# A change to a kernel

A Trainium2 kernel in raw Bass for eight cores. Each change is traced through the code before it is run; then its result is given, and at the end why.

## The inputs

From the reference program:

~~~python
kernel_name = 'mk_flamingo_gated_d4_seqx_r8_6dfb48'
~~~

The reference program's inputs, by name, type and shape, before any split over the cores:

~~~text
x: float32 [4, 512, 128]
ctx_1024: float32 [4, 77, 128]
mask_Bx1xSxS2_if1: int32 [4, 1, 512, 77]
mask_BxS2_bk0: bool [4, 77]
g_xattn: float32 [4]
g_ffn: float32 [4]
L0_xattn_qkv_w: float32 [384, 128]
L0_xattn_qkv_b: float32 [384]
L0_xattn_sa_out_w: float32 [128, 128]
L0_xattn_sa_out_b: float32 [128]
L0_xattn_in_proj_w: float32 [384, 128]
L0_xattn_in_proj_b: float32 [384]
L0_xattn_mha_out_w: float32 [128, 128]
L0_xattn_mha_out_b: float32 [128]
L0_xattn_lin1_w: float32 [512, 128]
L0_xattn_lin1_b: float32 [512]
L0_xattn_lin2_w: float32 [128, 512]
L0_xattn_lin2_b: float32 [128]
L0_xattn_ln1_g: float32 [128]
L0_xattn_ln1_b: float32 [128]
L0_xattn_ln2_g: float32 [128]
L0_xattn_ln2_b: float32 [128]
L0_xattn_ln3_g: float32 [128]
L0_xattn_ln3_b: float32 [128]
L0_ffn_gate_w: float32 [16, 128]
L0_ffn_gate_b: float32 [16]
L0_ffn_We1: float32 [16, 128, 64]
L0_ffn_be1: float32 [16, 64]
L0_ffn_We2: float32 [16, 64, 128]
L0_ffn_be2: float32 [16, 128]
L0_ffn_We3: float32 [16, 128, 64]
L0_ffn_be3: float32 [16, 64]
L0_ffn_ws1: float32 [128, 128]
L0_ffn_bs1: float32 [128]
L0_ffn_ws2: float32 [128, 128]
L0_ffn_bs2: float32 [128]
L0_ffn_ws3: float32 [128, 128]
L0_ffn_bs3: float32 [128]
L1_xattn_Wv: float32 [8, 8]
L1_xattn_Wk: float32 [8, 8]
L1_xattn_Wq: float32 [8, 8]
L1_xattn_Wo: float32 [128, 128]
L1_xattn_bo: float32 [128]
L1_ffn_gate_w: float32 [8, 128]
L1_ffn_gate_b: float32 [8]
L1_ffn_W1: float32 [8, 128, 512]
L1_ffn_b1: float32 [8, 512]
L1_ffn_W2: float32 [8, 512, 128]
L1_ffn_b2: float32 [8, 128]
L2_xattn_ln_x_w: float32 [128]
L2_xattn_ln_x_b: float32 [128]
L2_xattn_ln_l_w: float32 [128]
L2_xattn_ln_l_b: float32 [128]
L2_xattn_Wq: float32 [128, 512]
L2_xattn_Wkv: float32 [128, 1024]
L2_xattn_q_scale: float32 [64]
L2_xattn_k_scale: float32 [64]
L2_xattn_Wo: float32 [512, 128]
L2_xattn_ln_o_w: float32 [128]
L2_xattn_ln_o_b: float32 [128]
L2_ffn_gate_w: float32 [8, 128]
L2_ffn_expert_bias: float32 [8]
L2_ffn_w1: float32 [8, 128, 352]
L2_ffn_w2: float32 [8, 352, 128]
L2_ffn_w3: float32 [8, 128, 352]
L3_xattn_Wq1: float32 [128, 128]
L3_xattn_Wk1: float32 [128, 128]
L3_xattn_Wv1: float32 [128, 128]
L3_xattn_Wq2: float32 [128, 128]
L3_xattn_Wk2: float32 [128, 128]
L3_xattn_Wv2: float32 [128, 128]
L3_xattn_fc1_w: float32 [128, 128]
L3_xattn_fc1_b: float32 [128]
L3_xattn_fc2_w: float32 [128, 128]
L3_xattn_fc2_b: float32 [128]
L3_xattn_ln1_g: float32 [128]
L3_xattn_ln1_b: float32 [128]
L3_xattn_ln2_g: float32 [128]
L3_xattn_ln2_b: float32 [128]
L3_xattn_ln3_g: float32 [128]
L3_xattn_ln3_b: float32 [128]
L3_ffn_W_fc: float32 [512, 128]
L3_ffn_b_fc: float32 [512]
L3_ffn_A_fc: float32 [16, 128]
L3_ffn_B_fc: float32 [512, 16]
L3_ffn_W_proj: float32 [128, 512]
L3_ffn_b_proj: float32 [128]
L3_ffn_A_proj: float32 [16, 512]
L3_ffn_B_proj: float32 [128, 16]
~~~

## The kernel

This version passes the check below. Parts that the changes do not touch are left out, as marked.

~~~python
from contextlib import ExitStack
import concourse.bass as bass
from concourse import mybir
F32 = mybir.dt.float32
I32 = mybir.dt.int32
U8 = mybir.dt.uint8
U16 = mybir.dt.uint16
BF16 = mybir.dt.bfloat16
ALU = mybir.AluOpType
ACT = mybir.ActivationFunctionType
AX = mybir.AxisListType
P = 128
B, T, S2 = 4, 512, 77
NT = T // P
HALF = T // 2
CORES = 8
J = 2
OWN, OTHER = 0, 1
PAIR, ALONE = (OWN, OTHER), (OWN,)
# ... lines 20 to 26 stand in the diff
          + [f"l2_q{c}" for c in range(4)] + [f"l2_k{c}" for c in range(4)] + [f"l2_v{c}" for c in range(4)]
          + [f"l2_o{c}" for c in range(4)]
          + ["l3_q1", "l3_k1", "l3_v1", "l3_q2", "l3_k2", "l3_v2", "l3_f1", "l3_f2"]
# ... lines 30 to 39 left out
PAIR_NORMS = ["l0_in", "l0_1", "l0_2", "l0_3", "l0_moe", "l1_in", "l1_moe"]
# ... lines 41 to 49 left out
class Order:
    def __init__(self, *pair, own=()):
        self.pair, self.own = list(pair), list(own)
    def __call__(self, name, j=J - 1):
# ... lines 54 to 59 stand in the diff
    def tag(self, ins):
        ins.then_inc(self.s, 1)
        self.n += 1
    def settle(self):
        if self.n:
            self.eng.wait_ge(self.s, self.n)
    def link(self, ins):
        self.tag(ins)
        self.settle()
def flamingo_kernel(nc, x, ctx_t, ctx_k, attn_mask, key_mask, earlier, half, gates, blocks, cols, rows, consts, picks, own_values,
                    gate16, be2, l1_gate, l2_gate, We1, We2, We3, W1, W2, w1, w2, w3, A_fc, B_fc, A_proj, B_proj, out):
    with ExitStack() as ctx:
# ... lines 72 to 76 left out
        def sem(name):
            if name not in semaphores:
                semaphores[name] = ctx.enter_context(nc.semaphore(name))
            return semaphores[name]
        psum = ctx.enter_context(nc.psum_tensor("psum", [P, 8, 512], F32))
        def bank(j, k):
            return psum[:, 4 * j + k, :]
# ... lines 84 to 91 left out
        be2_sb = sb("be2_sb", [3 * 16, P])
        we1_sb = sb("we1_sb", [P, 16, 64])
        we3_sb = sb("we3_sb", [P, 16, 64])
        we2_sb = sb("we2_sb", [P, 8, P])
# ... lines 96 to 106 left out
        gated_bias = sb("gated_bias", [P, 2])
        lora_sb = sb("lora_sb", [16, 2, 512 + P])
        def blk(name):
            return blocks_sb[:, BLOCKS.index(name), :]
        def col(name):
            i = COLS.index(name)
            return cols_sb[:, i:i + 1]
# ... lines 114 to 121 left out
        def pair_pick(p):
            return picks_sb[0:48, P + 8 + p * P:P + 8 + (p + 1) * P].bitcast(BF16)
        XT = [sb(f"XT{j}", [P, T]) for j in range(J)]
        FA = [sb(f"FA{j}", [P, T]) for j in range(J)]
        FB = [sb(f"FB{j}", [P, T]) for j in range(J)]
        FC = [sb(f"FC{j}", [P, T]) for j in range(J)]
# ... lines 128 to 135 left out
        used = [0]
        def take(n, rows_=P):
            a = arena[0:rows_, used[0]:used[0] + n]
            used[0] += n
            assert used[0] <= 15104, used[0]
            return a
# ... lines 142 to 147 left out
        loaded_l0_moe = sem("loaded_l0_moe")
# ... lines 149 to 159 left out
        ROUNDS = [(0, 1), (B - 1, B - 2)]
# ... lines 161 to 181 left out
            nc.vector.tensor_copy(blk("l1_q"), psum[:, 1, 0:P]).then_inc(folded, 1)
# ... lines 183 to 195 left out
        def stages_of(r):
            LAST = r == len(ROUNDS) - 1
            def rsem(name):
                return sem(f"{name}_{r}")
# ... lines 200 to 227 left out
            def pe_keep_warm(dst, n):
                for _ in range(n):
                    nc.tensor.matmul(dst, picks_sb[:, 0:P].bitcast(BF16), picks_sb[:, 0:T].bitcast(BF16),
                                     start=True, stop=True)
            def pe_norm_in(pe, name, j, src, warm=None):
                for t in range(norm_tiles(name)):
                    last = nc.tensor.transpose(norm_bank(name, j, 3)[:, t * P:(t + 1) * P], src[:, t * P:(t + 1) * P], ident)
                last.then_inc(norm_in, 1)
                if j == lanes_of(name)[-1]:
                    if warm is None:
                        warm = PAIR_WARM if name in PAIR_NORMS else OWN_WARM if name in OWN_NORMS else HALF_WARM
                    pe_keep_warm(bank(j, 2) if name in PAIR_NORMS else psum[:, 2, :], warm)
            def pe_norm_out(pe, name, j):
                if in_attention(name, j):
                    pe.wait_ge(norm_xn, norm_tile(name, j, NT - 1))
                for t in range(norm_tiles(name)):
                    pe.wait_ge(norm_xn, norm_tile(name, j, t))
                    last = nc.tensor.transpose(norm_bank(name, j, 2)[:, t * P:(t + 1) * P], XN[j][:, t, :], ident)
                last.then_inc(norm_out, 1)
            def dve_norm_stats(dve, ch, name, j):
# ... lines 248 to 261 left out
            def dve_norm_scale(dve, name, j):
                dve.wait_ge(norm_rstd, norm(name, j))
                for t in range(norm_tiles(name)):
                    nc.vector.tensor_scalar(XN[j][:, t, :], norm_bank(name, j, 3)[:, t * P:(t + 1) * P],
                                            mv[j][:, t, 0:1], rstd[j][:, t:t + 1],
                                            ALU.subtract, ALU.mult).then_inc(norm_xn, 1)
            def dve_norm(dve, ch, name):
                for j in lanes_of(name):
                    dve_norm_stats(dve, ch, name, j)
                for j in lanes_of(name):
                    dve_norm_scale(dve, name, j)
# ... lines 273 to 278 left out
            def act_norm(act, name, buf, g=None, b=None, lanes=None):
                for j in lanes or lanes_of(name):
                    act.wait_ge(norm_out, norm(name, j))
                    dst = buf[j][:, :] if name in PAIR_NORMS else buf[OWN][:, tokens(j)]
                    src = norm_bank(name, j, 2)
                    if g is None:
                        ins = nc.scalar.activation(dst, src, ACT.Identity)
                    else:
                        ins = nc.scalar.activation(dst, src, ACT.Identity, bias=col(b), scale=col(g))
                    ins.then_inc(norm_T, 1)
# ... lines 289 to 295 left out
            att_scores = rsem("att_scores")
            att_centred = rsem("att_centred")
            att_exps = rsem("att_exps")
            att_inv = rsem("att_inv")
            att_normed = rsem("att_normed")
# ... lines 301 to 306 stand in the diff
            FLAT = HU * S2
            CHUNKS = -(-FLAT // P)
            GROUP = 32
            UNITS_OF = {"l0": 2, "l1": 4}
            HEAD_DIM = {"l0": 16, "l1": 8}
            att_units = {"l0": [(j, t, 0) for j in range(J) for t in range(NT)],
                         "l1": [(j, 2 * tp + s, h) for j in range(J) for tp in range(NT // 2) for h in range(2)
                                for s in range(2)]}
            att_base = {"l0": 0, "l1": len(att_units["l0"])}
            used[0] = 0
            RING = 4
            weights = [take(CHUNKS * P) for _ in range(RING)]
            weights_t = [take(CHUNKS * 2 * P).rearrange("p (c q) -> p c q", q=2 * P) for _ in range(4)]
            k_feat = [take(S2) for _ in range(J)]
            row_max = [take(HU) for _ in range(RING)]
            row_sum = [take(HU) for _ in range(RING)]
            row_inv = [take(HU) for _ in range(RING)]
            ATT_END = used[0]
# ... lines 325 to 332 stand in the diff
                return psum[:, 4 * j:4 * j + 2, :].rearrange("p b n -> p (b n)")[:, 4 * P - P:4 * P + 4 * P]
            def pe_keys_values(j, keys, values):
                nc.tensor.matmul(bank(j, 0)[:, 0:S2], keys, ctxT[j][:, :], start=True, stop=True)
                for c in range(CHUNKS):
                    last = nc.tensor.matmul(flat_values(j)[:, c * P:(c + 1) * P], ctx_flat[j][:, c * P:(c + 1) * P],
                                            values, start=True, stop=True)
                return last
# ... lines 340 to 342 left out
            def group_parts(layer, group):
                wide = GROUP // HEAD_DIM[layer] * S2
                half, g = (0, group) if layer == "l0" else divmod(group, 2)
                return half, range(g * wide // P, ((g + 1) * wide - 1) // P + 1)
            def score_banks(u):
# ... lines 348 to 355 stand in the diff
                units, base, ub = att_units[layer], att_base[layer], UNITS_OF[layer]
                def scores(n):
                    j, t, half = units[n]
                    u = base + n
                    if layer == "l0" and n == len(units) // J:
                        pe.wait_ge(l0_act, l0_a("q", 1))
                    if n >= 2:
                        pe.wait_ge(att_centred, u - 1)
                    for q in range(2):
                        h = half * HU + 4 * q
                        dst = psum[:, 2 * (u % 2) + q, 0:4 * S2]
                        if layer == "l1":
                            nc.tensor.matmul(dst, picks_sb[:, 0:P].bitcast(BF16),
                                             blocked[j][:, t * S2:(t + 1) * S2].unsqueeze(1).to_broadcast([P, 4, S2]),
                                             start=True, stop=False)
# ... lines 371 to 398 stand in the diff
                pe.wait_ge(att_padded, 1 if layer == "l0" else 2)
                for n in range(len(units)):
# ... lines 401 to 411 stand in the diff
                    u = base + n
                    act.wait_ge(att_centred, u + 1)
                    w = weights[u % RING][:, 0:FLAT]
# ... lines 415 to 418 left out
                for n in range(1, RING - 1):
                    exps(n)
                for n in range(len(units)):
# ... lines 422 to 432 stand in the diff
                units, base = att_units[layer], att_base[layer]
                def centre(n):
                    j, t, half = units[n]
                    u = base + n
                    w, m = weights[u % RING][:, 0:FLAT], row_max[u % RING]
                    s = score_banks(u)
                    dve.wait_ge(att_scores, u + 1)
                    if n >= RING:
                        dve.wait_ge(att_turned, u - RING + 1)
                    ch.link(nc.vector.tensor_reduce(m.rearrange("p (b h) -> p b h", b=2), s, AX.X, ALU.max))
                    nc.vector.tensor_tensor(by_bank(w), s, m.rearrange("p (b h) -> p b h", b=2).unsqueeze(3)
                                            .to_broadcast([P, 2, 4, S2]), ALU.subtract).then_inc(att_centred, 1)
# ... lines 445 to 447 left out
                for n in range(len(units)):
                    u = base + n
                    if n + 2 < len(units):
                        centre(n + 2)
# ... lines 452 to 466 stand in the diff
                        .then_inc(att_normed, 1)
                    if u - att_base[layer] in meanwhile:
                        meanwhile[u - att_base[layer]]()
            def att_halves(layer):
                return att_base[layer] + len(att_units[layer])
# ... lines 472 to 478 stand in the diff
            l0_d = Order("r1", "kv", "r2", "r3")
            used[0] = 0
            hidden = [take(4 * T) for _ in range(J)]
            def l0_attn_pe(pe):
# ... lines 483 to 500 left out
                for j in range(J):
                    pe_keys_values(j, blk("l0_k"), blk("l0_mv")).then_inc(l0_prod, 1)
                for j in range(J):
                    pe_norm_out(pe, "l0_1", j)
                for j in range(J):
                    pe.wait_ge(norm_T, norm("l0_1", j))
                    nc.tensor.matmul(bank(j, 3), blk("l0_q"), FA[j][:, :], start=True, stop=True).then_inc(l0_prod, 1)
                pe.wait_ge(l0_act, l0_a("q", 0))
                pe.wait_ge(l0_dve, l0_d("kv", 0))
                att_pe(pe, "l0", FB, lambda: pe.wait_ge(l0_dve, l0_d("kv", 1)))
                for j in range(J):
                    pe.wait_ge(l0_act, l0_a("ca", j))
                    nc.tensor.matmul(bank(j, 2), blk("l0_mo"), FC[j][:, :], start=True, stop=True).then_inc(l0_prod, 1)
                for j in range(J):
                    pe.wait_ge(l0_dve, l0_d("r2", j))
# ... lines 516 to 537 stand in the diff
                    act.wait_ge(l0_prod, l0_p("kv", j))
                    nc.scalar.activation(k_feat[j], bank(j, 0)[:, 0:S2], ACT.Identity, bias=col("l0_bk"))\
                        .then_inc(l0_act, 1)
                act_norm(act, "l0_1", FA, "ln1_g", "ln1_b")
                for j in range(J):
                    act.wait_ge(l0_prod, l0_p("q", j))
                    nc.scalar.activation(FB[j][:, :], bank(j, 3), ACT.Identity, bias=col("l0_bq")).then_inc(l0_act, 1)
                att_act(act, "l0", 0.25)
                for j in range(J):
                    act.wait_ge(att_pv, att_halves("l0"))
                    nc.scalar.activation(FC[j][:, :], psum[:, 6 + j, :], ACT.Identity, bias=col("l0_bmv")).then_inc(l0_act, 1)
                act_norm(act, "l0_2", FA, "ln2_g", "ln2_b")
                for j in range(J):
                    act.wait_ge(l0_prod, l0_p("up", j))
                    for c in range(4):
                        last = nc.scalar.activation(hidden[j][:, c * T:(c + 1) * T], bank(j, c), ACT.Relu,
                                                    bias=col(f"l0_bup{c}"))
                    last.then_inc(l0_act, 1)
                act_norm(act, "l0_3", FA, "ln3_g", "ln3_b")
            def l0_attn_dve(dve, ch):
# ... lines 558 to 569 left out
                for j in range(J):
                    dve.wait_ge(l0_prod, l0_p("sa", j))
# ... lines 572 to 574 left out
                def keys_values(j):
                    dve.wait_ge(l0_act, l0_a("k", j))
# ... lines 577 to 582 left out
                att_dve(dve, ch, "l0", lambda: keys_values(1))
                for j in range(J):
                    dve.wait_ge(l0_prod, l0_p("mo", j))
# ... lines 586 to 600 stand in the diff
                for j in range(J):
                    nc.gpsimd.memset(ctx_flat[j][:, FLAT:], 0.0)
                    nc.gpsimd.tensor_copy(by_head(ctx_flat[j][:, 0:FLAT]),
                                          ctxT[j][:, :].unsqueeze(1).to_broadcast([P, HU, S2])).then_inc(ctx_flat_made, 1)
# ... lines 605 to 608 left out
            route_e = rsem("route_e")
            route_x = rsem("route_x")
            route = Order("l0", own=("l1", "l2"))
# ... lines 612 to 626 left out
            def route_exp(act, name, n, js=PAIR):
                act.wait_ge(route_e, route(name, js[-1]))
                l = every(js, both_logit)[:, :, 0:n]
                nc.scalar.activation(l, l, ACT.Exp).then_inc(route_x, len(js))
# ... lines 631 to 672 left out
            def turned(dst, n):
                return dst.bitcast(BF16)[0:3 * n, 0:T]
            def pe_turn_combine(pe, dst, j, n):
                for t in range(NT):
                    i = (j * NT + t) * 3 * n
                    last = nc.tensor.transpose(turned(dst, n)[:, t * P:(t + 1) * P], both_parts[:, i:i + 3 * n],
# ... lines 679 to 783 stand in the diff
                sc, s16 = both_score[:, :, :], both_score[:, :, :].rearrange("p t (g i) -> p (t g) i", i=4)
                ch.link(nc.vector.tensor_tensor(sc, both_logit[:, :, :],
                                                rows_sb[:, 0:16].unsqueeze(1).to_broadcast([P, JT, 16]), ALU.add))
# ... lines 787 to 797 left out
                ch.link(nc.vector.tensor_tensor(group_a, group_a, group_b, ALU.add))
                ch.link(nc.vector.tensor_scalar(group_a, group_a, 1.0, -LOW, ALU.subtract, ALU.mult))
# ... lines 800 to 829 stand in the diff
            l1_a = Order("k", "ca")
            l1_dve = rsem("l1_dve")
            l1_keys = rsem("l1_keys")
            def l1_head_keys(eng, j):
                return eng.tensor_tensor(k_heads[j].rearrange("p (h s) -> p h s", s=S2),
                                         k_feat[j].unsqueeze(1).to_broadcast([P, 16, S2]),
                                         const("heads8").unsqueeze(2).to_broadcast([P, 16, S2]), ALU.mult)
            def l1_out_bank(j):
                return psum[:, 4, :] if LAST and j == OTHER else bank(j, 2) if not LAST else psum[:, 6, :]
            def l1_out_pe(pe, j):
                pe.wait_ge(l1_act, l1_a("ca", j))
                nc.tensor.matmul(l1_out_bank(j), blk("l1_o"), FC[j][:, :], start=True, stop=True).then_inc(l1_prod, 1)
            def l1_heads_act(act, j):
                act.wait_ge(att_pv, att_base["l1"] + len(att_units["l1"]) // J * (j + 1))
                nc.scalar.activation(FC[j][:, :], psum[:, 6 + j, :], ACT.Copy).then_inc(l1_act, 1)
            def l1_add_dve(dve, j):
                dve.wait_ge(l1_prod, l1_p("o", j))
                nc.vector.scalar_tensor_tensor(XT[j][:, :], l1_out_bank(j), tg_sb[:, 1:2], XT[j][:, :],
                                               ALU.mult, ALU.add).then_inc(x_new, 1)
            def l1_attn_pe(pe):
                for j in range(J):
                    pe.wait_ge(x_new, x_blk("l0_moe", j))
                    pe_norm_in(pe, "l1_in", j, XT[j][:, :], warm=12)
                    if j == 0:
                        pe_keys_values(1, blk("l1_q"), blk("l1_v")).then_inc(l1_prod, 1)
                def normed(j):
                    pe_norm_out(pe, "l1_in", j)
                    if j == 0:
# ... lines 858 to 866 stand in the diff
                    for j in range(J):
                        l1_out_pe(pe, j)
# ... lines 869 to 874 left out
            def l1_attn_act(act):
                for j in range(J):
                    act.wait_ge(l1_prod, l1_p("kv", j))
                    nc.scalar.activation(k_feat[j], bank(j, 0)[:, 0:S2], ACT.Copy).then_inc(l1_act, 1)
# ... lines 879 to 881 left out
                if LAST:
                    l1_heads_act(act, OTHER)
                    act_norm(act, "l1_moe", FA, lanes=(OWN,))
                else:
                    for j in range(J):
                        l1_heads_act(act, j)
# ... lines 888 to 910 stand in the diff
                att_pool(pool, "l1", {13: lambda: pool_norm(pool, "l1_moe", (OWN,))} if LAST else {})
            E8 = 8
            EARLY = 7
            l1m_prod = rsem("l1m_prod")
            l1m_p = Order("gate", own=("count", "turn"))
            l1m_route = rsem("l1m_route")
# ... lines 917 to 930 left out
            before = sb("before", [P, 2, NT + 1, E8])
# ... lines 932 to 958 left out
            def l1_moe_pe(pe):
# ... lines 960 to 962 left out
                def turn():
# ... lines 964 to 968 left out
                def front(e):
# ... lines 970 to 979 left out
                def back(e):
# ... lines 981 to 1025 left out
            def l1_moe_act(act):
                for e in range(E8):
# ... lines 1028 to 1030 left out
                    for c in range(4):
                        last = nc.scalar.activation(m1_hid[e % 2][:, c * T:(c + 1) * T], psum[:, c, :], ACT.Relu,
                                                    bias=col(f"l1_b1_{e}_{c}"))
# ... lines 1034 to 1227 left out
                def values(kc, bank_):
                    lhs = FB[j][:, key_cols(kc)] if kc < 4 else kv_ctx[:, :]
                    nc.tensor.matmul(psum[0:key_rows(kc), bank_, :], lhs, blk4("l2_v0"),
                                     start=True, stop=True).then_inc(l2_v, 1)
# ... lines 1232 to 1550 left out
                def back(n):
                    e, c = n // HC, n % HC
                    m = hid_rows(c)
                    pe.wait_ge(l2m_hid, n + 1)
                    nc.tensor.matmul(psum[:, 6, :], l2w2_sb[0:m, e, c, :], m2_hid[n % 2][0:m, :],
                                     start=(e == 0 and c == 0), stop=(e == E8 - 1 and c == HC - 1)).then_inc(l2m_back, 1)
# ... lines 1557 to 1706 left out
                def outputs_of(t):
                    pe.wait_ge(s3_move, t + 1)
                    for s in range(t + 1):
                        last = nc.tensor.matmul(summed(t // 2)[:, t % 2 * P:(t % 2 + 1) * P], v1[:, s, :],
                                                s3_p[t % 2][:, s * P:(s + 1) * P], start=(s == 0), stop=(s == t))
                    last.then_inc(s3_z, 1)
# ... lines 1713 to 1945 left out
        L0_MOE_LOADS = [
            (gate16_sb[:, :], gate16)] + [
            (be2_sb[k * 16:(k + 1) * 16, :], be2) for k in range(3)] + [
            (we1_sb[:, :, :], We1.rearrange("e d i -> d e i")), (we3_sb[:, :, :], We3.rearrange("e d i -> d e i")),
            (we2_sb[:, :, :], We2.rearrange("(p two) i d -> (two i) p d", two=2))]
# ... lines 1951 to 1963 left out
        SP, PE, ACTIVATION, DVE, POOL = range(5)
# ... lines 1965 to 2089 left out
    for core in range(CORES):
# ... lines 2091 to 2106 left out
~~~

## The check

Each version is built for the chip and then run in the instruction-level simulator with its race detector on. The run must end, and the outputs must be finite and agree with the reference within bounds. A version can fail by a data race, a semaphore race, a deadlock, NaN or inf, wrong values, a read of memory that it has not written, or a refusal by the build. The simulator fills memory that was never written with NaN and refuses most reads of bytes that still belong to an earlier tile. The race detector takes semaphore waits and drains, with what follows from them, as order. Queue order serves between TensorE's matmuls and transposes, except in the row-tile case below; on another engine it does not order a compute instruction's write after an earlier compute instruction's read, whatever the distance. It also counts as data races, when nothing orders them, two engines on one PSUM bank and 32-partition quadrant, reads included; two matmuls from different row tiles of one tiling mode into one bank and quadrant; and two Pool instructions in which different Q7 cores both read or both write the same 16 partitions, the cores being counted from each operand's start partition. A wait on an engine's compute instruction covers its earlier compute instructions. Most reads of SBUF or PSUM bytes last written under another tensor's name are refused, padding included.

## Change 1, to the kernel above

~~~diff
--- before.py
+++ after.py
@@ -20,7 +20,7 @@
 EPS = 1e-5
 LOW = -1e30
 CAP = 320
-PAIR_WARM, OWN_WARM, HALF_WARM = 13, 8, 5
+PAIR_WARM, OWN_WARM, HALF_WARM, L0_WARM, FFN_WARM = 13, 8, 5, (4, 6, 4), (4, 2)
 BLOCKS = (["l0_v", "l0_sa", "l0_q", "l0_k", "l0_mv", "l0_mo"] + [f"l0_up{c}" for c in range(4)]
           + [f"l0_down{c}" for c in range(4)] + ["l0_s1", "l0_s3", "l0_s2"]
           + ["l1_q", "l1_k", "l1_v", "l1_o"]
@@ -54,6 +54,11 @@
         if name in self.pair:
             return self.pair.index(name) * J + j + 1
         return len(self.pair) * J + self.own.index(name) + 1
+class Steps:
+    def __init__(self, *steps):
+        self.steps = list(steps)
+    def __call__(self, name, j=0):
+        return self.steps.index((name, j)) + 1
 class Chain:
     def __init__(self, eng, s):
         self.eng, self.s, self.n = eng, s, 0
@@ -301,6 +306,8 @@
             att_turned = rsem("att_turned")
             att_moved = rsem("att_moved")
             att_pv = rsem("att_pv")
+            att_last_normed = sem("att_last_normed")
+            att_last_moved = sem("att_last_moved")
             ctx_flat_made = rsem("ctx_flat_made")
             att_padded = rsem("att_padded")
             HU = 8
@@ -325,8 +332,9 @@
             KEPT = 15104 - J * (2 * HU * S2 + 2 * CHUNKS * P)
             used[0] = max(ATT_END, KEPT)
             k_heads = [take(2 * HU * S2) for _ in range(J)]
+            v_flat = [take(CHUNKS * P).rearrange("p (c f) -> p c f", f=P) for _ in range(J)]
             ctx_flat = [take(CHUNKS * P) for _ in range(J)]
-            v_flat = [take(CHUNKS * P).rearrange("p (c f) -> p c f", f=P) for _ in range(J)]
+            CTX_AT = used[0] - J * CHUNKS * P
             mask_in = [FC[j][:, 0:NT * S2].bitcast(I32) for j in range(J)]
             blocked = [sb(f"blocked{j}", [P, NT * S2], BF16)[:, :] for j in range(J)]
             def flat_values(j):
@@ -348,8 +356,15 @@
                 return psum[:, 2 * (u % 2):2 * (u % 2) + 2, 0:4 * S2].rearrange("p b (h s) -> p b h s", s=S2)
             def by_bank(w):
                 return w.rearrange("p (b h s) -> p b h s", b=2, s=S2)
-            def turned_chunks():
-                return psum[:, 4:6, :].rearrange("p b n -> p (b n)")[:, 0:CHUNKS * P]
+            def turned_chunks(layer, n):
+                first = 2 * ((att_base[layer] + n + 1) % 2) if n == len(att_units[layer]) - 2 else 4
+                return psum[:, first:first + 2, :].rearrange("p b n -> p (b n)")[:, 0:CHUNKS * P]
+            def att_done(layer, n):
+                return att_base[layer] - (layer == "l1") + n + 1
+            def tile_ends(layer):
+                if layer == "l0":
+                    return {n: n % NT for n in range(J * NT)}
+                return {n: att_units["l1"][n][1] for n in range(len(att_units["l1"])) if att_units["l1"][n][2] == 1}
             def by_head(w):
                 return w.rearrange("p (h s) -> p h s", s=S2)
             def att_pe(pe, layer, Q, second_batch, meanwhile={}):
@@ -371,28 +386,41 @@
                         last = nc.tensor.matmul(dst, Q[j][:, t * P:(t + 1) * P], k_heads[j][:, h * S2:(h + 4) * S2],
                                                 start=(layer == "l0"), stop=True)
                     last.then_inc(att_scores, 1)
+                ends, last_unit = tile_ends(layer), len(units) - 1
                 def turn(n):
                     u = base + n
-                    pe.wait_ge(att_normed, u + 1)
-                    if n >= 1:
-                        pe.wait_ge(att_moved, u)
+                    if n == last_unit:
+                        pe.wait_ge(att_last_normed, 2 * r + 1 + (layer == "l1"))
+                        pe.wait_ge(att_moved, att_done(layer, n - 2))
+                    else:
+                        pe.wait_ge(att_normed, att_done(layer, n))
+                        if 1 <= n < last_unit - 1:
+                            pe.wait_ge(att_moved, att_done(layer, n - 1))
                     for c in range(CHUNKS):
-                        last = nc.tensor.transpose(turned_chunks()[:, c * P:(c + 1) * P],
+                        last = nc.tensor.transpose(turned_chunks(layer, n)[:, c * P:(c + 1) * P],
                                                    weights[u % RING][:, c * P:(c + 1) * P], ident)
                     last.then_inc(att_turned, 1)
-                def outputs_of(b):
-                    j, t, _ = units[ub * b]
-                    pe.wait_ge(att_moved, base + ub * (b + 1))
+                def outputs_of(n):
+                    j, t = units[n][0], ends[n]
+                    b = n // ub
+                    if n >= last_unit - 1:
+                        pe.wait_ge(att_last_moved, 2 * r + 1 + (layer == "l1"))
+                    if n == last_unit:
+                        pe.wait_ge(att_moved, att_done(layer, n - 1))
+                    elif n == last_unit - 1:
+                        pe.wait_ge(att_moved, att_done(layer, n - 1))
+                    else:
+                        pe.wait_ge(att_moved, att_done(layer, n))
                     parts_of = [group_parts(layer, g) for g in range(P // GROUP)]
                     for i in range(max(len(chunks) for _, chunks in parts_of)):
                         for g, (half, chunks) in enumerate(parts_of):
                             if i < len(chunks):
                                 rows_ = slice(g * GROUP, (g + 1) * GROUP)
                                 w = weights_t[(b * ub // 2 + half) % 4]
-                                last = nc.tensor.matmul(psum[rows_, 6 + j, t * P:(t + 2) * P],
-                                                        v_flat[j][:, chunks[i], rows_], w[:, chunks[i], :],
+                                last = nc.tensor.matmul(psum[rows_, 6 + j, t * P:(t + 1) * P],
+                                                        v_flat[j][:, chunks[i], rows_], w[:, chunks[i], t % 2 * P:(t % 2 + 1) * P],
                                                         start=(i == 0), stop=(i == len(chunks) - 1))
-                    last.then_inc(att_pv, ub)
+                    last.then_inc(att_pv, ub // 2)
                 for n in range(RING):
                     scores(n)
                 second_batch()
@@ -401,11 +429,16 @@
                     if n + RING < len(units):
                         scores(n + RING)
                     turn(n)
-                    if n >= ub and n % ub == 0:
-                        outputs_of(n // ub - 1)
+                    if n - 1 in ends:
+                        outputs_of(n - 1)
                     if n in meanwhile:
                         meanwhile[n]()
-                outputs_of(len(units) // ub - 1)
+                outputs_of(last_unit)
+            def turned_home(n):
+                return weights_t[n // 2 % 4][:, :, n % 2 * P:(n % 2 + 1) * P]
+            def tile_outputs(layer, n):
+                ub = UNITS_OF[layer]
+                return att_base[layer] + ub * (n // ub) + ub // 2 * (n % 2 + 1)
             def att_act(act, layer, scale, second_norm=None, meanwhile={}):
                 units, base = att_units[layer], att_base[layer]
                 def exps(n):
@@ -422,11 +455,13 @@
                     u, g, s = base + n, n // 2, n % 2
                     if n + RING - 1 < len(units):
                         exps(n + RING - 1)
+                    if n == len(units) - 2:
+                        continue
                     act.wait_ge(att_turned, u + 1)
                     if g >= 4:
-                        act.wait_ge(att_pv, base + 2 * (g - 4) + 2)
-                    nc.scalar.activation(weights_t[g % 4][:, :, s * P:(s + 1) * P],
-                                         turned_chunks().rearrange("p (c q) -> p c q", q=P), ACT.Copy).then_inc(att_moved, 1)
+                        act.wait_ge(att_pv, tile_outputs(layer, n - 8))
+                    nc.scalar.activation(turned_home(n), turned_chunks(layer, n).rearrange("p (c q) -> p c q", q=P), ACT.Copy)\
+                        .then_inc(att_moved, 1)
                     if n in meanwhile:
                         meanwhile[n]()
             def att_dve(dve, ch, layer, second_batch, meanwhile={}):
@@ -452,15 +487,26 @@
                     dve.wait_ge(att_exps, u + 1)
                     ch.link(nc.vector.tensor_reduce(row_sum[u % RING], by_head(weights[u % RING][:, 0:FLAT]), AX.X, ALU.add))
                     if n >= RING:
-                        dve.wait_ge(att_normed, u - RING + 1)
+                        dve.wait_ge(att_normed, att_done(layer, n - RING))
                     nc.vector.reciprocal(row_inv[u % RING], row_sum[u % RING]).then_inc(att_inv, 1)
                     if n in meanwhile:
                         meanwhile[n]()
+                n = len(units) - 1
+                w = by_head(weights[(base + n) % RING][:, 0:FLAT])
+                ch.settle()
+                dve.wait_ge(att_inv, base + n + 1)
+                nc.vector.tensor_tensor(w, w, row_inv[(base + n) % RING].unsqueeze(2).to_broadcast([P, HU, S2]), ALU.mult)\
+                    .then_inc(att_last_normed, 1)
+                dve.wait_ge(att_turned, base + n)
+                if n - 1 >= 8:
+                    dve.wait_ge(att_pv, tile_outputs(layer, n - 1 - 8))
+                nc.vector.tensor_copy(turned_home(n - 1), turned_chunks(layer, n - 1).rearrange("p (c q) -> p c q", q=P))\
+                    .then_inc(att_last_moved, 1)
             def att_pool(pool, layer, meanwhile={}):
                 for u in range(RING):
                     last = nc.gpsimd.memset(weights[u][:, FLAT:], 0.0)
                 last.then_inc(att_padded, 1)
-                for u in range(att_base[layer], att_base[layer] + len(att_units[layer])):
+                for u in range(att_base[layer], att_base[layer] + len(att_units[layer]) - 1):
                     pool.wait_ge(att_inv, u + 1)
                     w = by_head(weights[u % RING][:, 0:FLAT])
                     nc.gpsimd.tensor_tensor(w, w, row_inv[u % RING].unsqueeze(2).to_broadcast([P, HU, S2]), ALU.mult)\
@@ -472,7 +518,8 @@
             x_new = rsem("x_new")
             x_blk = Order("l0_attn", "l0_moe", "l1_attn", "l1_moe", "l2_attn", "l2_moe", own=("l3_attn", "l3_ffn"))
             l0_prod = rsem("l0_prod")
-            l0_p = Order("sa", "kv", "q", "mo", "up", "down")
+            l0_p = Steps(*[(n, j) for n in ("sa", "kv", "q", "mo") for j in range(J)],
+                         ("up", 0), ("up", 1), ("down", 0), ("down", 1))
             l0_act = rsem("l0_act")
             l0_a = Order("k", "q", "ca", "up")
             l0_dve = rsem("l0_dve")
@@ -516,22 +563,32 @@
                     pe_norm_in(pe, "l0_2", j, FB[j][:, :])
                 for j in range(J):
                     pe_norm_out(pe, "l0_2", j)
-                for j in range(J):
+                def up(j):
                     pe.wait_ge(norm_T, norm("l0_2", j))
                     for c in range(4):
                         last = nc.tensor.matmul(bank(j, c), blk(f"l0_up{c}"), FA[j][:, :], start=True, stop=True)
                     last.then_inc(l0_prod, 1)
-                for j in range(J):
-                    pe.wait_ge(l0_act, l0_a("up", j))
-                    for c in range(4):
+                def down(j, chunks):
+                    if chunks[0] == 0:
+                        pe.wait_ge(l0_act, l0_a("up", j))
+                    for c in chunks:
                         last = nc.tensor.matmul(bank(j, 0), blk(f"l0_down{c}"), hidden[j][:, c * T:(c + 1) * T],
                                                 start=(c == 0), stop=(c == 3))
-                    last.then_inc(l0_prod, 1)
-                for j in range(J):
+                    if chunks[-1] == 3:
+                        last.then_inc(l0_prod, 1)
+                def third_norm(j):
                     pe.wait_ge(l0_dve, l0_d("r3", j))
-                    pe_norm_in(pe, "l0_3", j, FB[j][:, :])
-                for j in range(J):
-                    pe_norm_out(pe, "l0_3", j)
+                    pe_norm_in(pe, "l0_3", j, FB[j][:, :], 0)
+                up(0)
+                up(1)
+                down(0, (0, 1, 2, 3))
+                down(1, (0,))
+                third_norm(0)
+                down(1, (1, 2, 3))
+                pe_keep_warm(bank(1, 2), FFN_WARM[0])
+                pe_norm_out(pe, "l0_3", 0)
+                third_norm(1)
+                pe_keep_warm(bank(1, 2), FFN_WARM[1])
             def l0_attn_act(act):
                 act_norm(act, "l0_in", FA)
                 for j in range(J):
@@ -586,15 +643,26 @@
                     nc.vector.scalar_tensor_tensor(FB[j][:, :], bank(j, 2), col("l0_bmo"), FA[j][:, :],
                                                    ALU.add, ALU.add).then_inc(l0_dve, 1)
                 dve_norm(dve, ch, "l0_2")
-                for j in range(J):
+                def third_sum(j):
                     dve.wait_ge(l0_prod, l0_p("down", j))
                     nc.vector.scalar_tensor_tensor(FB[j][:, :], bank(j, 0), col("l0_bdown"), FA[j][:, :],
                                                    ALU.add, ALU.add).then_inc(l0_dve, 1)
-                dve_norm(dve, ch, "l0_3")
-                for j in range(J):
+                def to_x(j):
                     dve.wait_ge(norm_T, norm("l0_3", j))
                     nc.vector.scalar_tensor_tensor(XT[j][:, :], FA[j][:, :], tg_sb[:, 0:1], XT[j][:, :],
                                                    ALU.mult, ALU.add).then_inc(x_new, 1)
+                third_sum(0)
+                dve_norm_stats(dve, ch, "l0_3", 0)
+                dve_norm_scale(dve, "l0_3", 0)
+                third_sum(1)
+                to_x(0)
+                dve_norm_stats(dve, ch, "l0_3", 1)
+                dve_norm_stats(dve, ch, "l0_moe", 0)
+                dve_norm_scale(dve, "l0_3", 1)
+                dve_norm_scale(dve, "l0_moe", 0)
+                to_x(1)
+                dve_norm_stats(dve, ch, "l0_moe", 1)
+                dve_norm_scale(dve, "l0_moe", 1)
             def l0_attn_pool(pool):
                 pool_norm(pool, "l0_in")
                 pool.wait_ge(ctx_in, 16 * 2 * J * (r + 1))
@@ -679,105 +747,133 @@
                                                picks_sb[:, 0:P].bitcast(BF16))
                 return last
             used[0] = 0
-            combine_t = [take(T, 48).bitcast(BF16)[:, 0:T] for _ in range(J)]
+            combine_t = [take(T // 2, 48).bitcast(BF16) for _ in range(J)]
             combine_f = [take(T, 48) for _ in range(J)]
-            m0_gate = [take(T) for _ in range(J)]
-            m0_mid = [take(T) for _ in range(J)]
-            m0_hid = [take(T) for _ in range(J)]
-            m0_lin = [take(T) for _ in range(J)]
-            L0_EARLY = 6
-            m0_early = [take(T) for _ in range(L0_EARLY)]
+            m0_gate = [take(T) for _ in range(2)]
+            m0_lin = [take(T) for _ in range(2)]
+            m0_mid = [[take(T) for _ in range(8)] for _ in range(J)]
+            m0_shared = [FC[j][:, :] for j in range(J)]
+            m0_hid = [FB[0][:, :], FB[1][:, :], FC[0][:, :], FC[1][:, :]]
             pair_sums = take(4 * JT * 6)
             group_sc = take(4 * JT)
             group_a = take(4 * JT)
             group_b = take(4 * JT)
+            assert used[0] <= CTX_AT
             PAIRS = 8
             l0m_prod = rsem("l0m_prod")
-            l0m_p = Order("gate", "turn", "y")
+            l0m_p = Order("gate", "turn")
             l0m_route = rsem("l0m_route")
             l0m_ct = rsem("l0m_ct")
             l0m_early = rsem("l0m_early")
             l0m_pair = rsem("l0m_pair")
             l0m_mid = rsem("l0m_mid")
             l0m_front = rsem("l0m_front")
-            l0m_silu = rsem("l0m_silu")
             l0m_hid = rsem("l0m_hid")
             l0m_back = rsem("l0m_back")
-            l0m_units = [(p, j) for p in range(PAIRS) for j in range(J)]
-            l0m_ahead = l0m_units[:L0_EARLY] + [(PAIRS, j) for j in range(J)]
+            l0m_products = [(p, j) for j in range(J) for p in (PAIRS, *range(PAIRS))]
+            SECOND, THIRD, TURN = 2, 9, 15
+            def product_banks(v):
+                slot = v % 2 if v < THIRD else (v - THIRD) % 3
+                return (bank(slot, 0), bank(slot, 1)) if slot < 2 else (bank(0, 2), bank(1, 2))
+            def product_waits(v):
+                return v - 1 if v < THIRD + 2 else v - 2
+            l0m_units = [(p, j) for j in range(J) for p in range(PAIRS)]
+            def spread_bank(u):
+                p, j = l0m_units[u]
+                return bank(j, (2, 0, 1)[p % 3])
             def l0_moe_pe(pe):
-                for j in range(J):
+                def norm_begins(j):
                     pe.wait_ge(x_new, x_blk("l0_attn", j))
-                    pe_norm_in(pe, "l0_moe", j, XT[j][:, :])
-                for j in range(J):
-                    pe_norm_out(pe, "l0_moe", j)
-                pe.wait_ge(loaded_l0_moe, 16 * len(L0_MOE_LOADS))
-                for j in range(J):
+                    pe_norm_in(pe, "l0_moe", j, XT[j][:, :], 0)
+                def gate(j):
                     pe.wait_ge(norm_T, norm("l0_moe", j))
                     pe_logits(pe, bank(j, 2), FA[j], gate16_sb[:, :], 16).then_inc(l0m_prod, 1)
-                def products(p, j):
+                def products(v):
+                    p, j = l0m_products[v]
                     if p < PAIRS:
                         w1_, w3_ = we1_sb[:, 2 * p:2 * p + 2, :], we3_sb[:, 2 * p:2 * p + 2, :]
                     else:
                         w1_, w3_ = blk("l0_s1"), blk("l0_s3")
-                    nc.tensor.matmul(bank(j, 0), w1_, FA[j][:, :], start=True, stop=True)
-                    return nc.tensor.matmul(bank(j, 1), w3_, FA[j][:, :], start=True, stop=True)
-                for v, (p, j) in enumerate(l0m_ahead):
-                    if v == L0_EARLY:
-                        for i in range(J):
-                            pe.wait_ge(l0m_route, i + 1)
-                            pe_turn_combine(pe, bank(i, 2), i, 16).then_inc(l0m_prod, 1)
-                    if v >= J:
-                        pe.wait_ge(l0m_pair, v - J + 1)
-                    products(p, j).then_inc(l0m_early, 1)
-                for j in range(J):
-                    pe.wait_ge(l0m_mid, len(l0m_ahead) - J + j + 1)
-                    nc.tensor.matmul(bank(j, 3), blk("l0_s2"), m0_hid[j], start=True, stop=False).then_inc(l0m_back, 1)
+                    if v >= 2:
+                        pe.wait_ge(l0m_pair, product_waits(v))
+                    if v == THIRD + 2:
+                        pe.wait_ge(route_e, route("l0", J - 1))
+                    gate_bank, lin_bank = product_banks(v)
+                    nc.tensor.matmul(gate_bank, w1_, FA[j][:, :], start=True, stop=True)
+                    nc.tensor.matmul(lin_bank, w3_, FA[j][:, :], start=True, stop=True).then_inc(l0m_early, 1)
+                def shared(j):
+                    pe.wait_ge(l0m_mid, l0m_products.index((PAIRS, j)) + 1)
+                    nc.tensor.matmul(bank(j, 3), blk("l0_s2"), m0_shared[j], start=True, stop=False).then_inc(l0m_back, 1)
                 def front(u):
                     p, j = l0m_units[u]
-                    if u < J:
+                    if p == 0:
                         pe.wait_ge(l0m_ct, j + 1)
+                    elif p < 3:
+                        pe.wait_ge(l0m_pair, len(l0m_products))
                     else:
-                        pe.wait_ge(l0m_hid, u - J + 1)
-                    last = nc.tensor.matmul(bank(j, 2), pair_pick(p), combine_t[j], start=True, stop=True)
-                    if u >= L0_EARLY:
-                        last = products(p, j)
-                    last.then_inc(l0m_front, 1)
+                        pe.wait_ge(l0m_hid, u - 2)
+                    nc.tensor.matmul(spread_bank(u), pair_pick(p), combine_t[j], start=True, stop=True).then_inc(l0m_front, 1)
                 def back(u):
                     p, j = l0m_units[u]
+                    if p == 0:
+                        nc.tensor.matmul(bank(j, 3), be2_sb[:, :], combine_f[j], start=False, stop=False)
                     pe.wait_ge(l0m_hid, u + 1)
-                    nc.tensor.matmul(bank(j, 3), we2_sb[:, p, :], m0_hid[j], start=False, stop=(p == PAIRS - 1))\
+                    nc.tensor.matmul(bank(j, 3), we2_sb[:, p, :], m0_hid[u % 4], start=False, stop=(p == PAIRS - 1))\
                         .then_inc(l0m_back, 1)
+                norm_begins(0)
+                pe_keep_warm(bank(1, 0), L0_WARM[0])
+                pe_norm_out(pe, "l0_3", 1)
+                pe_keep_warm(bank(1, 0), L0_WARM[1])
+                norm_begins(1)
+                pe_norm_out(pe, "l0_moe", 0)
+                pe_keep_warm(bank(1, 0), L0_WARM[2])
+                pe.wait_ge(loaded_l0_moe, 16 * len(L0_MOE_LOADS))
+                gate(0)
+                for v in range(SECOND):
+                    products(v)
+                pe_norm_out(pe, "l0_moe", 1)
+                products(SECOND)
+                gate(1)
+                for v in range(SECOND + 1, len(l0m_products)):
+                    products(v)
+                    if v == 5:
+                        shared(0)
+                    elif v == 14:
+                        shared(1)
+                    elif v == TURN:
+                        pe.wait_ge(l0m_pair, TURN)
+                        for j in range(J):
+                            pe.wait_ge(l0m_route, j + 1)
+                            pe_turn_combine(pe, bank(j, 2), j, 16).then_inc(l0m_prod, 1)
+                for u in range(2):
+                    front(u)
                 for u in range(len(l0m_units)):
-                    front(u)
-                    if u < J:
-                        nc.tensor.matmul(bank(u, 3), be2_sb[:, :], combine_f[u], start=False, stop=False)
-                    if u >= 1:
-                        back(u - 1)
-                pe_keys_values(0, blk("l1_q"), blk("l1_v")).then_inc(l1_prod, 1)
-                back(len(l0m_units) - 1)
+                    if u + 2 < len(l0m_units):
+                        front(u + 2)
+                    back(u)
+                    if u == PAIRS + 2:
+                        pe_keys_values(0, blk("l1_q"), blk("l1_v")).then_inc(l1_prod, 1)
             def l0_moe_act(act):
-                act_norm(act, "l0_moe", FA)
-                route_exp(act, "l0", 16)
-                for v, (p, j) in enumerate(l0m_ahead):
-                    if v == L0_EARLY:
+                act_norm(act, "l0_moe", FA, lanes=(0,))
+                for v, (p, j) in enumerate(l0m_products):
+                    if v == SECOND:
+                        act_norm(act, "l0_moe", FA, lanes=(1,))
+                    elif v == SECOND + 2:
+                        route_exp(act, "l0", 16)
+                    elif v == TURN + 1:
                         for i in range(J):
                             act.wait_ge(l0m_prod, l0m_p("turn", i))
-                            nc.scalar.activation(combine_f[i], turned(bank(i, 2), 16), ACT.Copy)
-                            nc.scalar.activation(combine_t[i], turned(bank(i, 2), 16), ACT.Copy).then_inc(l0m_ct, 1)
+                            nc.scalar.activation(combine_t[i], turned(bank(i, 2), 16), ACT.Copy)
+                            nc.scalar.activation(combine_f[i], turned(bank(i, 2), 16), ACT.Copy).then_inc(l0m_ct, 1)
                     act.wait_ge(l0m_early, v + 1)
-                    if v >= J:
-                        act.wait_ge(l0m_mid, v - J + 1)
-                    nc.scalar.activation(m0_gate[j], bank(j, 0), ACT.Silu, bias=col(f"be1_{p}" if p < PAIRS else "bs1"))
-                    nc.scalar.activation(m0_lin[j], bank(j, 1), ACT.Identity,
-                                         bias=col(f"be3_{p}" if p < PAIRS else "bs3")).then_inc(l0m_pair, 1)
-                for u, (p, j) in enumerate(l0m_units):
-                    if u >= L0_EARLY:
-                        act.wait_ge(l0m_front, u + 1)
-                        act.wait_ge(l0m_hid, u - J + 1)
-                        nc.scalar.activation(m0_gate[j], bank(j, 0), ACT.Silu, bias=col(f"be1_{p}")).then_inc(l0m_silu, 1)
+                    if v >= 2:
+                        act.wait_ge(l0m_mid, v - 1)
+                    name = f"_{p}" if p < PAIRS else ""
+                    gate_bank, lin_bank = product_banks(v)
+                    nc.scalar.activation(m0_gate[v % 2], gate_bank, ACT.Silu, bias=col("be1" + name if name else "bs1"))
+                    nc.scalar.activation(m0_lin[v % 2], lin_bank, ACT.Identity,
+                                         bias=col("be3" + name if name else "bs3")).then_inc(l0m_pair, 1)
             def l0_moe_dve(dve, ch):
-                dve_norm(dve, ch, "l0_moe")
                 dve.wait_ge(l0m_prod, l0m_p("gate", J - 1))
                 route_centre(ch, "l0", lambda j: token_logits(bank(j, 2), 16), 16)
                 route_softmax(dve, ch, "l0", 16)
@@ -800,30 +896,27 @@
                 ch.link(nc.vector.tensor_tensor(s16, s16, group_a.unsqueeze(2).to_broadcast([P, 4 * JT, 4]), ALU.add))
                 choose_two(ch, sc, 16, const("first16"))
                 combine_two(ch, 16).then_inc(l0m_route, J)
-                for u, (p, j) in enumerate(l0m_units):
-                    if u < L0_EARLY:
-                        dve.wait_ge(l0m_mid, u + 1)
-                        mid = m0_early[u]
-                    else:
-                        mid = m0_mid[j]
-                        if p == PAIRS - 2:
-                            ch.tag(nc.vector.tensor_scalar(XT[j][:, :], XT[j][:, :], gated_bias[:, 0:1], None, ALU.add))
-                        dve.wait_ge(l0m_silu, u - L0_EARLY + 1)
-                        ch.link(nc.vector.scalar_tensor_tensor(mid, bank(j, 1), col(f"be3_{p}"), m0_gate[j],
-                                                               ALU.add, ALU.mult))
-                    dve.wait_ge(l0m_front, u + 1)
-                    dve.wait_ge(l0m_back, u + 1)
-                    nc.vector.tensor_tensor(m0_hid[j], bank(j, 2), mid, ALU.mult).then_inc(l0m_hid, 1)
-                for j in range(J):
-                    dve.wait_ge(l0m_back, len(l0m_units) + j + 1)
+                for j in range(J):
+                    ch.tag(nc.vector.tensor_scalar(XT[j][:, :], XT[j][:, :], gated_bias[:, 0:1], None, ALU.add))
+                def to_x(j):
+                    dve.wait_ge(l0m_back, J + PAIRS * (j + 1))
                     nc.vector.scalar_tensor_tensor(XT[j][:, :], bank(j, 3), tg_sb[:, 4:5], XT[j][:, :],
                                                    ALU.mult, ALU.add).then_inc(x_new, 1)
+                for u, (p, j) in enumerate(l0m_units):
+                    dve.wait_ge(l0m_mid, l0m_products.index((p, j)) + 1)
+                    dve.wait_ge(l0m_front, u + 1)
+                    if u >= 2:
+                        dve.wait_ge(l0m_back, J if u < 4 else J + u - 3)
+                    nc.vector.tensor_tensor(m0_hid[u % 4], spread_bank(u), m0_mid[j][p], ALU.mult).then_inc(l0m_hid, 1)
+                    if u == PAIRS + 1:
+                        to_x(0)
+                to_x(1)
             def l0_moe_pool(pool):
                 pool_norm(pool, "l0_moe")
-                for v, (p, j) in enumerate(l0m_ahead):
+                for v, (p, j) in enumerate(l0m_products):
                     pool.wait_ge(l0m_pair, v + 1)
-                    dst = m0_early[v] if p < PAIRS else m0_hid[j]
-                    nc.gpsimd.tensor_tensor(dst, m0_gate[j], m0_lin[j], ALU.mult).then_inc(l0m_mid, 1)
+                    dst = m0_mid[j][p] if p < PAIRS else m0_shared[j]
+                    nc.gpsimd.tensor_tensor(dst, m0_gate[v % 2], m0_lin[v % 2], ALU.mult).then_inc(l0m_mid, 1)
             l1_prod = rsem("l1_prod")
             l1_p = Order("kv", "o")
             l1_act = rsem("l1_act")
@@ -858,9 +951,10 @@
                         pe_keep_warm(bank(1, 2), 6)
                     pe.wait_ge(norm_T, norm("l1_in", j))
                     pe.wait_ge(l1_dve, j + 1)
+                    pe.wait_ge(l1_keys, j + 1)
                 def second_batch():
                     normed(1)
-                    pe.wait_ge(l1_keys, 1)
+                    pe.wait_ge(l1_keys, 2)
                 normed(0)
                 if not LAST:
                     att_pe(pe, "l1", FA, second_batch)
@@ -888,23 +982,32 @@
             def l1_attn_dve(dve, ch):
                 for j in range(J):
                     dve_norm_stats(dve, ch, "l1_in", j)
+                dve_norm_scale(dve, "l1_in", 0)
+                def bias(j):
+                    ch.tag(nc.vector.tensor_scalar(XT[j][:, :], XT[j][:, :], gated_bias[:, 1:2], None, ALU.add))
                 def values(j):
-                    dve_norm_scale(dve, "l1_in", j)
                     dve.wait_ge(l1_act, l1_a("k", j))
                     return dve_own_values(j, "l1")
-                ch.tag(values(0))
-                l1_head_keys(nc.vector, 0).then_inc(l1_dve, 1)
+                values(0).then_inc(l1_dve, 1)
+                dve_norm_scale(dve, "l1_in", 1)
                 def second_batch():
                     values(1).then_inc(l1_dve, 1)
-                    for j in range(J):
-                        ch.tag(nc.vector.tensor_scalar(XT[j][:, :], XT[j][:, :], gated_bias[:, 1:2], None, ALU.add))
+                    if LAST:
+                        bias(OWN)
                 att_dve(dve, ch, "l1", second_batch,
                         {11: lambda: l1_add_dve(dve, OWN), 13: lambda: dve_norm_stats(dve, ch, "l1_moe", OWN),
                          14: lambda: dve_norm_scale(dve, "l1_moe", OWN)} if LAST else {})
+                bias(OTHER)
                 if not LAST:
+                    bias(OWN)
+                    ch.settle()
                     for j in range(J):
                         l1_add_dve(dve, j)
+                else:
+                    ch.settle()
             def l1_attn_pool(pool):
+                pool.wait_ge(l1_act, l1_a("k", 0))
+                l1_head_keys(nc.gpsimd, 0).then_inc(l1_keys, 1)
                 pool_norm(pool, "l1_in")
                 pool.wait_ge(l1_act, l1_a("k", 1))
                 l1_head_keys(nc.gpsimd, 1).then_inc(l1_keys, 1)
~~~

### Trace

1. Hunks, in order.
- Constants `L0_WARM` and `FFN_WARM`; class `Steps`, which counts (name, j) pairs.
- Semaphores `att_last_normed` and `att_last_moved`, shared by both rounds.
- Arena order becomes `k_heads`, `v_flat`, `ctx_flat`, with `CTX_AT` marking the start of `ctx_flat`.
- `turned_chunks` puts the last-but-one unit in a score bank pair. `att_done` and `tile_ends` are new, and outputs go out per tile.
- DVE norms the last unit and moves the last-but-one. ACT and Pool each skip one.
- l0 feed-forward and third norm are interleaved by lane.
- l0 MoE: new arena carving, all products first, three bank pairs, `m0_hid` in FB/FC, `to_x(0)` inside the loop, and `pe_keys_values(0)` at `u == PAIRS + 2`.
- l1: head keys of lane 0 move from DVE to Pool, `l1_keys` counts both lanes, and the biases move.

2. Attention counts. l0 has 8 units and l1 has 16, with `att_base["l1"]` = 8. ACT moves 7 and Pool norms 7 in l0, so `att_done("l1", n)` = 8 - 1 + n + 1 = n + 8 is right. `2 * r + 1 + (layer == "l1")` gives 1, 2, 3, 4, matching one increment per layer and round. `att_pv` rises by 1 per l0 tile (8) and by 2 per l1 tile (16), so `att_halves` still holds.

3. Does a score bank get overwritten while still read? `turn(6)` of l0 has first = 2 * (7 % 2) = 2, so banks 2 and 3, which held the scores of unit 7. It waits for `att_normed` 7. Pool's unit 6 waits for `att_inv` 7, and DVE issued `centre(7)` in trip 5, before that reciprocal. The wait covers it. In l1, n = 14 gives 2 * (23 % 2) = 2, and the same chain holds.

4. Does the tail hang? PE: `turn(6)`; `turn(7)` waits for `att_last_normed`; `outputs_of(6)` waits for `att_last_moved`. DVE norms unit 7 on its own `att_inv` and `att_exps`, then waits for `att_turned` 7, given by `turn(6)`. ACT moves unit 7 after `att_turned` 8. No cycle.

5. Slots of `weights_t`. In l1, DVE writes the home of n = 14, `weights_t[3]`, first half. Its old reader is `outputs_of(6)`. `tile_outputs("l1", 6)` = 8 + 4 + 2 = 14, the value after that tile (tiles 2, 3 and 6 give 10, 12 and 14). Ordered. Whether an ACT `meanwhile` has key 14, which the `continue` would skip, stands in lines left out.

6. Feed-forward. `down(1, (0,))` opens a group in bank(1, 0), and `third_norm(0)` works for lane 0, outside it. `third_norm(1)` waits for `r3` of lane 1, so the later warm matmuls into bank(1, 0) come after DVE's read of it. Norm order on PE and DVE is l0_3 0, l0_3 1, l0_moe 0, l0_moe 1 for outputs and scales alike.

7. Arena offsets in columns. CHUNKS = 5 and FLAT = 616. KEPT = 15104 - 2 * (1232 + 1280) = 10080. ATT_END = 2560 + 5120 + 154 + 96 = 7930, so the carve starts at 10080. `k_heads[0]` is 10080 to 11312, `k_heads[1]` to 12544, `v_flat` to 13824 and `ctx_flat` to 15104. `k_feat` is 7680 to 7834.

8. MoE carve from 0: `combine_t` to 512, `combine_f` to 1536, `m0_gate` to 2560, `m0_lin` to 3584. `m0_mid[0]` runs to 7680 and `m0_mid[1]` from 7680 to 11776. The sums end at 12064, so the assertion against 13824 holds. `m0_mid[1][0]` covers `k_feat`. `m0_mid[1][4]` is 9728 to 10240, `[5]` to 10752, `[6]` to 11264 and `[7]` to 11776. The last four overlap `k_heads[0]`.

9. Is `k_feat` written too early? PE issues `pe_keys_values(0, ...)` at u = 10 after `back(10)`, which waited for `l0m_hid` 11. DVE's read of `m0_mid[1][0]` is u = 8, so it is covered. ACT then writes `k_feat[0]` after `act.wait_ge(l1_prod, l1_p("kv", 0))`, value 1. This one closes. The banks written, 0 and 1, were last read by DVE at u = 7 or earlier, also covered.

10. Is `k_heads[0]` written too early? The new Pool lines are `pool.wait_ge(l1_act, l1_a("k", 0))`, value 1, then `l1_head_keys(nc.gpsimd, 0)`, which writes 10080 to 11312. The chain behind that value is `l0m_hid` ≥ 11, then PE at u = 10, `l1_prod` 1, ACT's copy and `l1_act` 1. It covers DVE's units 0 to 10 only.

11. DVE reads `m0_mid[1][4]` to `[7]` at u = 12 to 15, through `nc.vector.tensor_tensor(m0_hid[u % 4], spread_bank(u), m0_mid[j][p], ALU.mult)`. Does anything hold Pool until those end? Pool's own `l0_moe_pool` waits, after its norm, for `l0m_pair` only, so it finishes after all products, which come before the units. Its `l1_attn_pool` begins with the `l1_act` wait. Neither `x_new` nor a later `l0m_hid` is waited for there. ACT's l1 stage likewise begins with `l1_prod`. By the printed lines nothing orders the Pool write against the DVE reads at u = 12 to 15.

12. Did the old form have this? DVE wrote `k_heads[0]` after `dve_norm_scale(dve, "l1_in", 0)`, which depends on the final `x_new`, and the old MoE buffers ended lower. Both protections go with this change. Lane 1's keys come after `pool_norm(pool, "l1_in")`, whose input needs the lane's `x_new`, so they are safe.

13. Other MoE reuse. `m0_hid[2]` and `[3]` share FC with `m0_shared`. At u = 2 DVE waits for `l0m_back` ≥ 2, after both `shared` matmuls. At u = 4 it waits for J + 1 = 3, the read of `m0_hid[0]` by back(0). `to_x(0)` waits for 2 + 8 = 10, back(7). These close.

14. Weighing. Step 11 finds a Pool write and DVE reads of the same SBUF columns (10080 to 11312) with no order between them, in both rounds. The cover of the waits ends at unit 10 on every schedule. Changed values in `m0_mid[1]` could also follow, but the race detector would report the access itself. No hang or build refusal was found. The forecast is a data race on the arena between `k_heads[0]` and `m0_mid[1][4..7]`.

Verdict before the run: it fails with a data race (chance of passing: 8 in 100).

### Result

The version failed with a data race.

~~~text
PsumBankConflict: PSUM bank conflict (core 0): Activation READ(psum) and the earlier PE WRITE(psum) both use PSUM bank 0, partitions 0-31, and nothing orders them: the earlier instruction is PE instruction #306 and engine Activation is only synchronized with PE instructions through #305.
Prior Instruction I-903 :  PE Matmult wait:S[l0m_pair_0]>=8 out=[dt.float32@psum_set:[[4096, 128], [1, 512]]] in=[dt.float32@FA1_set:[[512, 128], [1, 512]], dt.float32@blocks_sb_set+1792:[[6784, 128], [1, 128]]] start_tensor_calc=True stop_tensor_calc=True tile_size=(128, 128) tile_position=(0, 0) 
Current Instruction I-3253 : ACT Activation wait:S[l0m_mid_0]>=7 out=[dt.float32@arena_set+1536:[[15104, 128], [1, 512]]] in=[dt.float32@psum_set:[[4096, 128], [1, 512]], dt.float32@cols_sb_set+24:[[98, 128], [1, 1]], 1, 0] func=ActivationFunctionType.Silu 
~~~

## Trying a fix

Activation I-3253 waits for `l0m_mid` 7, so it is v = 8: its Silu reads `bank(0, 0)`. PE I-903 reads `FA1` and waits for `l0m_pair` 8: it is v = 9. `product_banks` gives v = 8 slot 8 % 2 = 0 and v = 9 slot (9 - 9) % 3 = 0, while pair 8 covers only v = 7. The new `THIRD` starts the three-slot cycle on the wrong parity. It must be even: 10 makes slots 0, 1, 0, 1, 2 from v = 8. The same slip sits at `TURN`: with 9, v = 17 overwrites the turned banks before ACT copies them. With 10, slot 2 is last used by v = 15, so the turn needs pair 16. Step 11's `k_heads[0]` race also stands and needs Pool to wait for all 16 `l0m_hid` counts.

~~~diff
--- before.py
+++ after.py
@@ -772,5 +772,5 @@
             l0m_back = rsem("l0m_back")
             l0m_products = [(p, j) for j in range(J) for p in (PAIRS, *range(PAIRS))]
-            SECOND, THIRD, TURN = 2, 9, 15
+            SECOND, THIRD, TURN = 2, 10, 16
             def product_banks(v):
                 slot = v % 2 if v < THIRD else (v - THIRD) % 3
@@ -1008,4 +1008,5 @@
             def l1_attn_pool(pool):
                 pool.wait_ge(l1_act, l1_a("k", 0))
+                pool.wait_ge(l0m_hid, len(l0m_units))
                 l1_head_keys(nc.gpsimd, 0).then_inc(l1_keys, 1)
                 pool_norm(pool, "l1_in")
~~~

Products 9, 10 and 11 then reuse banks last read by 7, 8 and 9, covered by pair 8, 9 and 10; later ones reuse v - 3 behind v - 2. The turn follows pair 16, and product 17 takes slot 1. ACT copies before v = 17, so no cycle arises. Pool's new wait depends on no later Pool work. The remaining risk is another fault in the reordered norms or attention tail, partly in lines left out. Chance of passing: 66 in 100.

The patched version passed the check.

The run confirms that the patched version passes; it was not run on a chip. `THIRD` = 10 cures the reported fault, but no run tested `TURN` = 16 or Pool's wait alone. "later ones reuse v - 3" fails for 12, slot 2's first product, which waits for `route_e` instead because the gate logits lay in its banks. The patch gives up overlap of Pool's lane 0 keys with DVE's units 11 to 15.

## Why change 1 failed

Before the change each lane's products kept to `bank(j, 0)` and `bank(j, 1)`. In `l0m_ahead`, product v from 2 on reused the banks of v - 2 and waited for pair v - 1; the later products, in `front`, waited for `l0m_hid`. No product used `bank(j, 2)`, where the turned combine stood.

The deciding rule is the checker's bank rule, and the Trainium skill's PSUM page states it for the chip: TensorE writing and ScalarE reading one bank and quadrant collide, and the colliding reads mostly return wrong data. The fault is therefore one on the chip too: if the two accesses overlap in time, or if product 9's matmul writes before ACT reads, product 8 can be read wrong.

The trace in hindsight. The failure was forecast from another cause than the one reported. Step 14, "a data race on the arena between `k_heads[0]` and `m0_mid[1][4..7]`", is not what the run reported first: that is PSUM bank 0, products 8 and 9. Step 13 checked other MoE reuse, but no step ran `product_banks`, though step 1 listed "three bank pairs".

The arena overlap of steps 8 to 11 recounts correctly (10080 to 11312 against 9728 to 11776, cover ending at unit 10), but no run shows it. In the patched version the layout stays, and `pool.wait_ge(l0m_hid, len(l0m_units))` puts Pool's write after DVE's last read.

Steps 5 and 6 touched left-out lines (ACT's `meanwhile`, `norm_bank`).

To carry over. When a change switches a bank rotation from one period to another, list slot and wait value for the trips on both sides of the switch, and for any other use of those banks in between.
